# A change to a kernel

A Trainium2 kernel in raw Bass. Each change is traced through the code before it is run; then its result is given, and at the end why.

## The inputs

From the reference program:

~~~python
kernel_name = 'mk_decoder_preln_d1_seqx_r4_9ad3fe'
~~~

The reference program's inputs, by name, type and shape:

~~~text
x: float32 [16, 128, 256]
ctx_1024: float32 [16, 128, 256]
L0_attn_latent_w: float32 [256, 72]
L0_attn_latent_b: float32 [72]
L0_attn_Wd_w: float32 [16, 256, 72]
L0_attn_Wd_b: float32 [16, 72]
L0_attn_out_w: float32 [1152, 256]
L0_attn_out_b: float32 [256]
L0_xattn_w: float32 [1, 1, 256]
L0_xattn_u: float32 [1, 1, 256]
L0_ffn_router_w: float32 [8, 256]
L0_ffn_w_gate: float32 [8, 512, 256]
L0_ffn_w_up: float32 [8, 512, 256]
L0_ffn_w_down: float32 [8, 256, 512]
~~~

## The kernel

This version passes the check below. Parts that the changes do not touch are left out, as marked.

~~~python
import numpy as np
import concourse.bass as bass
from concourse import mybir
from contextlib import ExitStack
B, T, C = 16, 128, 256
H, L = 16, 72
NE, F = 8, 512
GB = 4
# ... lines 9 to 14 stand in the diff
    def add(self, make, *waits, sig=True):
        need = {}
        for w in waits:
            if w is None:
                continue
            s, v = w
            need[id(s)] = (s, max(v, need.get(id(s), (s, 0))[1]))
        for s, v in need.values():
            if self.met.get(id(s), 0) < v:
                self.met[id(s)] = v
                self.ops.append(("wait", s, v))
        if sig:
            self.count += 1
        self.ops.append(("do", make, self.sem if sig else None))
        return (self.sem, self.count)
    def dma(self, make, sem, total, *waits):
        self.add(make, *waits, sig=False)
        self.ops[-1] = ("dma", make, sem)
        return (sem, total)
    def play(self, eng):
        for kind, a, b in self.ops:
            if kind == "wait":
                eng.wait_ge(a, b)
            elif kind == "dma":
                a(eng).then_inc(b, 16)
            else:
# ... lines 41 to 47 stand in the diff
    ALU = mybir.AluOpType
    ACT = mybir.ActivationFunctionType
    AX = mybir.AxisListType
    ctx = ExitStack()
    with ctx:
        def sb(name, shape, dt=fp32, stack=ctx):
            return stack.enter_context(nc.sbuf_tensor(name, shape, dt))
        def sem(name):
            return ctx.enter_context(nc.semaphore(name))
# ... lines 57 to 81 stand in the diff
        KT = [sb(f"KT{i}", [L, 2, 512], f32r, s1) for i in range(2)]
        V = [sb(f"V{i}", [128, 2, GB, L], f32r, s1) for i in range(2)]
        Vf = sb("Vf", [128, GB, L], fp32, s1)
        qT = [sb(f"qT{i}", [L, 2, 4, 512], f32r, s1) for i in range(2)]
        Ow = sb("Ow", [L, 2, H, C], f32r, s1)
        Lw = sb("Lw", [128, 2, 2, L], f32r, s1)
        obr = sb("obr", [1, 2, C], f32r, s1)
        onr = sb("onr", [1, 128], f32r, s1)
        EB = [sb(f"EB{i}", [128, 4, 128], fp32, s1) for i in range(2)]
        PT = sb("PT", [128, 2, 512], f32r, s1)
        ZT = sb("ZT", [L, 2, 512], f32r, s1)
        maskr = sb("maskr", [128, 4, 128], f32r, s1)
        identr = sb("identr", [128, 128], f32r, s1)
# ... lines 95 to 103 stand in the diff
        off = [0]
        def piece(n):
            off[0] += n
            return small[:, off[0] - n:off[0]]
        mv1 = piece(32).rearrange("p (b s) -> p b s", s=2)
        st = piece(24).rearrange("p (b s) -> p b s", s=6)
        rs1 = piece(16)
        ve = piece(16)
        tt = piece(16)
        mv2 = piece(8).rearrange("p (b s) -> p b s", s=2)
        rs2 = piece(4)
        nr = piece(4)
        mr = piece(4)
        NM = [piece(4) for _ in range(2)]
        SM = [piece(4) for _ in range(2)]
        lbc = piece(1)
        lbb = piece(L)
        wdb_s = piece(H)
        xws = piece(2)
        xus = piece(2)
        ew = piece(2)
        rwf = piece(16)
        rt = piece(14 * 32).rearrange("p (n b e) -> p n b e", n=14, e=NE)
# ... lines 127 to 137 stand in the diff
        x_in = []
        rWd = arena[:, 0:2304].rearrange("p (k h l) -> p k h l", k=2, h=H)
        rOw = raw[:, :].rearrange("p (h c) -> p h c", h=H)
        rLw = arena[:, 2304:2304 + 2 * L].rearrange("p (k l) -> p k l", k=2)
        def load_x(g):
            x_in.append(SP.dma(lambda e: e.dma_start(X[:, GB * g:GB * g + GB, :], xv[:, GB * g:GB * g + GB, :]), s_x[g], 16))
        load_x(0)
        n_small = 0
        for dst, src in ((lbc[0:L, :], lb.rearrange("(l a) -> l a", a=1)),
                         (lbb, lb.rearrange("(a l) -> a l", a=1).broadcast_to([128, L])),
                         (wdb_s[0:L, :], wdb), (xws, xw), (xus, xu), (rwf, rw),
                         (obf[0:1, :], ob.rearrange("(a c) -> a c", a=1)), (rLw, lw)):
            n_small += 16
# ... lines 151 to 160 stand in the diff
        mf = EX[:, 0:2, :].rearrange("p a (b s) -> p (a b) s", s=128)
        t = PL.add(lambda e: e.memset(mf, 0.0))
# ... lines 163 to 169 stand in the diff
                yield
                t = DVE.add(lambda e: e.tensor_tensor(tt[:, 0:n], y, y, ALU.mult), t)
                t = DVE.add(lambda e: e.scalar_tensor_tensor(out=tt[:, 0:n], in0=tt[:, 0:n], scalar=-0.5, in1=v, op0=ALU.mult, op1=ALU.mult), t)
                t = DVE.add(lambda e: e.scalar_tensor_tensor(out=y, in0=tt[:, 0:n], scalar=1.5, in1=y, op0=ALU.add, op1=ALU.mult), t)
            return t
        def stats(b0, mv, y, *waits):
            ts = [DVE.add(lambda e, b=b: e.bn_stats(st[:, b, :], X[:, b0 + b, :]), *waits) for b in range(2)]
            yield
            ts += [DVE.add(lambda e, b=b: e.bn_stats(st[:, b, :], X[:, b0 + b, :]), *waits) for b in range(2, 4)]
            yield
            for b in range(GB):
                t = DVE.add(lambda e, b=b: e.bn_aggr(mv[:, b, :], st[:, b, :]), ts[b])
            t = DVE.add(lambda e: e.tensor_scalar(ve[:, 0:GB], mv[:, :, 1], EPS, None, ALU.add), t)
            return (yield from rsqrt(ve[:, 0:GB], y, GB, t))
        def split(hi, lo, src, *waits):
            a = SC.add(lambda e: e.activation(hi, src, ACT.Copy), *waits)
            return a, DVE.add(lambda e: e.tensor_tensor(lo, src, hi.bitcast(fp32), ALU.subtract), a)
        def split_bias(hi, lo, src, bias, *waits):
            a = SC.add(lambda e: e.activation(hi, src, ACT.Identity, bias=bias), *waits)
            return a, DVE.add(lambda e: e.scalar_tensor_tensor(out=lo, in0=src, scalar=bias, in1=hi.bitcast(fp32),
                                                               op0=ALU.add, op1=ALU.subtract), a)
        def mm3(o, lt, rt_, start, stop, *waits, skip=False):
            for n, (a, b) in enumerate(((0, 0), (0, 1), (1, 0))):
                r = PE.add(lambda e, a=a, b=b, s=start and n == 0, z=stop and n == 2:
                           e.matmul(o, lt(a), rt_(b), start=s, stop=z, skip_group_check=skip),
                           *(waits if n == 0 else ()), sig=stop and n == 2)
            return r
        state = {"tr": [None, None], "xn": None}
        def tr_free():
            return state["tr"]
        lw_ok = split(Lw[:, 0], Lw[:, 1], rLw, small_in)
# ... lines 201 to 206 stand in the diff
        wdb_ok = DVE.add(lambda e: e.tensor_scalar(wdb_s[0:L, :], wdb_s[0:L, :], 0.25, None, ALU.mult), small_in)
        def d0_fill():
            d = []
            for k in range(2):
                d.append(PL.add(lambda e, k=k: e.tensor_scalar(D0[:, k, :], arena[:, 0:517], ew[:, k:k + 1], None, ALU.add), ew_ok, zero_ok))
            t = None
            for k in range(2):
                t = PL.add(lambda e, k=k: e.memset(D0[:, k, 0:517:129], 0.0), d[k])
            return t
        ln1 = {}
        last_q = {}
        kv = {}
        def ln1_stats(g):
            ln1[g] = yield from stats(GB * g, mv1[:, GB * g:GB * g + GB, :], rs1[:, GB * g:GB * g + GB], x_in[g])
        def transposed(dst, w_free, *more):
            done = []
            for k in range(2):
                for b in range(GB):
                    p = PE.add(lambda e, b=b, k=k: e.transpose(TR[:, 128 * b:128 * b + 128], XN[:, b, 128 * k:128 * k + 128], ident[:, :]),
                               state["xn"], ident_ok, *tr_free(), sig=b == GB - 1)
                r = split(dst[:, 0, k, :], dst[:, 1, k, :], TR[:, :], p, w_free, *more)
                state["tr"] = list(r)
                done += r
                yield
            state["xn_free"] = p
            return done
# ... lines 233 to 239 stand in the diff
            state["xn"] = t
        def stage_a(g):
            yield from normalise(GB * g, mv1[:, GB * g:GB * g + GB, :], rs1[:, GB * g:GB * g + GB], ln1[g])
            yield
            xnT = xnTs[g % 2]
            xt = yield from transposed(xnT, last_q.get(g - 2))
            xt_ok[g] = xt
            i = g % 2
            old = kv_free.get(g - 2, ())
            for k in range(2):
                p = mm3(QB[0:L, :], lambda a, k=k: Lw[:, a, k, :], lambda a, k=k: xnT[:, a, k, :], k == 0, k == 1,
                        *xt, *lw_ok, *state.get("qb", ()))
            kt = split_bias(KT[i][:, 0, :], KT[i][:, 1, :], QB[0:L, :], lbc[0:L, :], p, *old)
            state["qb"] = kt
            yield
            for b in range(GB):
                if b == 2:
                    yield
                for k in range(2):
                    p = mm3(TR[:, L * b:L * b + L], lambda a, k=k, b=b: xnT[:, a, k, 128 * b:128 * b + 128],
# ... lines 260 to 272 left out
        def q_head(hg, j, bank=None):
# ... lines 274 to 290 left out
        ar = {"f": (), "s": None}
# ... lines 292 to 295 left out
        def stage_w(g, k):
# ... lines 297 to 302 left out
            a1 = SC.add(lambda e: e.activation(epv, tv, ACT.Exp), p, zero_ok, *ar["f"])
            a2 = SC.add(lambda e: e.activation(cuv, tv, ACT.Exp, bias=xus[:, k:k + 1]), small_in)
            d1 = DVE.add(lambda e: e.tensor_tensor(evv, tv, epv, ALU.mult), a1, a2)
            d2 = DVE.add(lambda e: e.tensor_tensor(cwv, tv, cuv, ALU.mult), a2)
# ... lines 307 to 312 left out
            p1 = PL.add(lambda e: e.tensor_tensor(cuv, cuv, fwd(FA), ALU.add), f1, a2, d2)
            p2 = PL.add(lambda e: e.tensor_tensor(cuv, cuv, bwd(FB), ALU.add), f2, p1)
# ... lines 315 to 370 left out
        def stage_o(n):
            g, hq, b = unit(n)
            o = PO[:, b // 2, 256 * (b % 2):256 * (b % 2) + 256]
            if hq == 0:
                for a in range(2):
                    PE.add(lambda e, a=a: e.matmul(o, onr[:, :], obr[:, a, :], start=a == 0 and b % 2 == 0, stop=False, skip_group_check=True),
                           on_ok, *ob_ok, state.get("o_free"), sig=False)
            for j in range(4):
                h = 4 * hq + j
                p = mm3(o, lambda a, j=j: ZT[:, a, 128 * j:128 * j + 128], lambda a, h=h: Ow[:, a, h, :], False, j == 3,
                        *z_ok[n], *ow_ok[hq], skip=True)
            o_done[n] = p
        ev_ = {}
        def e_add(g):
            v = X[:, GB * g:GB * g + GB, :]
            t = DVE.add(lambda e: e.tensor_tensor(v, PO[:, :, :].rearrange("p a (b c) -> p (a b) c", b=2), v, ALU.add),
                        o_done[16 * g + 15], state["xn"])
            state["o_free"] = t
            ev_["x1"] = t
        def e_ln2(g):
            t = yield from stats(GB * g, mv2, rs2, ev_["x1"], ev_.get("nr_free"))
            a = DVE.add(lambda e: e.tensor_scalar(nr, rs2, -1.0, None, ALU.mult), t)
            ev_["nr"] = DVE.add(lambda e: e.tensor_tensor(mr, mv2[:, :, 0], rs2, ALU.mult), t)
# ... lines 394 to 400 stand in the diff
            ev_["d"] = DVE.add(lambda e: e.scalar_tensor_tensor(out=EX[:, :, :].rearrange("p b c -> p (b c)"),
                                                                in0=EX[:, :, :].rearrange("p b c -> p (b c)"), scalar=1.0,
                                                                in1=WKd[:, :, :].rearrange("p b c -> p (b c)"), op0=ALU.add, op1=ALU.mult),
                               a, wk_ok["d"])
            wk_free["d"] = ev_["d"]
        def e_rec(g, b):
            r = DVE.add(lambda e: e.reciprocal(EX[:, b, :], EX[:, b, :]), ev_["d"])
            p = PL.add(lambda e: e.tensor_tensor(EX[:, b, :], EX[:, b, :], WKn[:, b, :], ALU.mult), r, wk_ok["n"])
            wk_free["n"] = p
            ev_["x2"] = PL.add(lambda e: e.tensor_tensor(X[:, GB * g + b, :], X[:, GB * g + b, :], EX[:, b, :], ALU.add), p, ev_["nr_free"])
# ... lines 411 to 432 stand in the diff
            m1, i1, z1, m2, i2, z2 = (
                red[:, 0, 0:4], red[:, 1, 0:4], red[:, 2, 0:4], red[:, 3, 0:4], red2[:, 0, 0:4], red2[:, 1, 0:4])
            add = DVE.add
            def tt_(o, p, q, op, *w):
                return add(lambda e: e.tensor_tensor(o, p, q, op), *w)
            def stt(o, p, sc, q, op0, op1, *w):
                return add(lambda e: e.scalar_tensor_tensor(out=o, in0=p, scalar=sc, in1=q, op0=op0, op1=op1), *w)
            n_abs = add(lambda e: e.tensor_scalar(ab, s, -1.0, None, ALU.mult), ev_["lg"], ev_.get("router"))
            n_abs = tt_(ab, ab, s, ALU.max, n_abs)
            t = add(lambda e: e.tensor_reduce(m1, s, AX.X, ALU.max), ev_["lg"])
            yield
            ta = tt_(a1, s, bc(m1), ALU.is_lt, t)
            ta = stt(key, a1, float(NE), ios, ALU.mult, ALU.add, ta, ios_ok)
            ta = add(lambda e: e.tensor_reduce(i1, key, AX.X, ALU.min), ta)
            ta = tt_(oh1, ios, bc(i1), ALU.is_equal, ta)
            ts2 = stt(s2, oh1, -3.0e38, s, ALU.mult, ALU.add, ta)
            def gate(m, sc, oh, z, e_, *w):
                f = tt_(a1, ab, bc(m), ALU.max, *w)
                d = tt_(dlt, bc(m), s, ALU.subtract, *w)
                f = stt(keep, a1, 0.02, dlt, ALU.mult, ALU.is_ge, f, d)
                yield
                d = tt_(m8, sc, bc(m), ALU.subtract, *w)
                x_ = SC.add(lambda e: e.activation(e_, m8, ACT.Exp), d)
                yield
                f = tt_(e_, e_, keep, ALU.mult, x_, f)
                f = add(lambda e: e.tensor_reduce(z, e_, AX.X, ALU.add), f)
                return add(lambda e: e.reciprocal(z, z), f)
            yield
            z1_ok = yield from gate(m1, s, oh1, z1, e1, t, n_abs, ta)
            yield
            t = add(lambda e: e.tensor_reduce(m2, s2, AX.X, ALU.max), ts2)
            tb = tt_(a1, s2, bc(m2), ALU.is_lt, t, z1_ok)
            tb = stt(key, a1, float(NE), ios, ALU.mult, ALU.add, tb)
            tb = add(lambda e: e.tensor_reduce(i2, key, AX.X, ALU.min), tb)
            tb = tt_(oh2, ios, bc(i2), ALU.is_equal, tb)
# ... lines 468 to 478 stand in the diff
        run_all(ln1_stats(0))
        wd_ok = [SC.add(lambda e: e.activation(Wd[:, 0], rWd, ACT.Copy, scale=0.25), wd_in)]
        wd_ok.append(DVE.add(lambda e: e.scalar_tensor_tensor(out=Wd[:, 1].rearrange("p k h l -> p (k h l)"),
                                                              in0=rWd.rearrange("p k h l -> p (k h l)"), scalar=0.25,
                                                              in1=Wd[:, 0].bitcast(fp32).rearrange("p k h l -> p (k h l)"),
                                                              op0=ALU.mult, op1=ALU.subtract), wd_ok[0]))
        run_all(stage_a(0))
        zero_ok = PL.add(lambda e: e.memset(arena[:, :], 0.0), *wd_ok, *lw_ok)
        d0_ok = d0_fill()
        for j in range(4):
            state["q" + YB.name] = state.get("q" + YB.name, ())
            q_head(0, j, YB if j % 2 else None)
        ow_ok, z_first = [], state["q" + YB.name]
        def split_ow():
# ... lines 493 to 506 stand in the diff
                yield
            if g:
                yield from e_second(g - 1)
# ... lines 510 to 522 stand in the diff
            yield from e_sig(g)
            yield
# ... lines 525 to 548 stand in the diff
            for _ in range(k):
                if next(work, 0) == 0:
                    return
                used[-1] += 1
        for n in range(NU + 3):
            state["step"] = n
            if n in (0, 19, 35, 51):
                assert next(work, 0) == 0, "side work is left over"
                work = side(n // 16)
                used.append(0)
# ... lines 559 to 562 left out
            turn()
            if n >= 3:
                stage_o(n - 3)
            turn(2)
            if n < NU:
                stage_n(n)
            if n // 4 + 1 < 4 * NG and n < NU:
                q_head(n // 4 + 1, n % 4)
# ... lines 571 to 643 stand in the diff
        def _(eng):
            SP.play(eng)
        @block.tensor
        def _(eng):
            PE.play(eng)
        @block.vector
        def _(eng):
            DVE.play(eng)
        @block.scalar
        def _(eng):
            SC.play(eng)
        @block.gpsimd
        def _(eng):
            PL.play(eng)
def _lay(inputs):
    g = {k: np.asarray(v) for k, v in inputs.items()}
    wg = g["L0_ffn_w_gate"].transpose(0, 2, 1).reshape(NE, 2, 128, F).transpose(0, 2, 1, 3).reshape(NE, 128, 2 * F)
    wu = g["L0_ffn_w_up"].transpose(0, 2, 1).reshape(NE, 2, 128, F).transpose(0, 2, 1, 3).reshape(NE, 128, 2 * F)
    wn = g["L0_ffn_w_down"].transpose(0, 2, 1).reshape(NE, 4, 128, C).transpose(0, 2, 1, 3).reshape(NE, 128, 4 * C)
    a = {
        "x": g["x"], "ctxin": g["ctx_1024"],
        "lw": g["L0_attn_latent_w"].reshape(2, 128, L).transpose(1, 0, 2),
        "lb": g["L0_attn_latent_b"],
        "wd": g["L0_attn_Wd_w"].reshape(H, 2, 128, L).transpose(2, 1, 0, 3),
        "wdb": g["L0_attn_Wd_b"].T,
        "ow": g["L0_attn_out_w"].reshape(H, L, C).transpose(1, 0, 2),
        "ob": g["L0_attn_out_b"],
        "xw": g["L0_xattn_w"].reshape(2, 128).T,
        "xu": g["L0_xattn_u"].reshape(2, 128).T,
        "rw": g["L0_ffn_router_w"].T.reshape(2, 128, NE).transpose(1, 0, 2).reshape(128, 2 * NE),
        "wf": np.concatenate([wg, wu, wn], axis=2),
    }
    return {k: np.ascontiguousarray(v) for k, v in a.items()}
def kernel(**inputs):
    import concourse.bacc as bacc
    from concourse.bass_utils import run_bass_kernel_spmd as run
    nc = bacc.Bacc("TRN2", target_bir_lowering=False, num_devices=1)
# ... lines 681 to 686 stand in the diff
~~~

## The check

Each version is built for the chip and then run in the instruction-level simulator with its race detector on. The run must end, and the outputs must be finite and agree with the reference within bounds. A version can fail by a data race, a semaphore race, a deadlock, NaN or inf, wrong values, a read of memory that it has not written, or a refusal by the build. The simulator fills memory that was never written with NaN and refuses most reads of bytes that still belong to an earlier tile.

## Change 1, to the kernel above

~~~diff
--- before.py
+++ after.py
@@ -9,6 +9,12 @@
 NG = B // GB
 NU = NG * 16
 EPS = 1e-5
+TN = B * T
+TW = 256
+CAP = TN + TW
+NT = (2 * TN + NE * (TW - 1)) // TW
+RW = C + 2
+NOWHERE = 1 << 20
 class Queue:
     def __init__(self, sem):
         self.sem, self.count, self.ops, self.met = sem, 0, [], {}
@@ -41,7 +47,7 @@
                 i = a(eng)
                 if b is not None:
                     i.then_inc(b, 1)
-def build(nc, x, ctxin, lw, lb, wd, wdb, ow, ob, xw, xu, rw, wf, out):
+def build(nc, x, ctxin, lw, lb, wd, wdb, ow, ob, xw, xu, rw, wf, out, xs):
     fp32 = mybir.dt.float32
     f32r = mybir.dt.float32r
     i32 = mybir.dt.int32
@@ -57,25 +63,27 @@
         PE, DVE, SC, PL = (Queue(sem(n)) for n in ("s_pe", "s_dve", "s_act", "s_pool"))
         SP = Queue(sem("s_sp"))
         X = sb("X", [128, B, C])
-        XN = sb("XN", [128, GB, C])
+        XN = sb("XN", [128, GB, RW])
         EX = sb("EX", [128, GB, C])
         WKn = sb("WKn", [128, GB, C])
         WKd = sb("WKd", [128, GB, C])
         arena = sb("arena", [128, 3072])
         D0 = sb("D0", [128, 2, 517])
         ident = sb("ident", [128, 128])
-        small = sb("small", [128, 1100])
+        small = sb("small", [128, 1794])
         rwr = sb("rwr", [128, 2, 2, NE], f32r)
-        LG = sb("LG", [128, B, NE])
-        DW = sb("DW", [128, B, NE])
+        LG = sb("LG", [128, GB, NE])
+        xnTb = sb("xnTb", [128, 2, 2, 512], f32r)
+        Utr = sb("Utr", [128, 128], f32r)
+        onem = sb("onem", [128, 128], f32r)
+        Mr = sb("Mr", [128, GB, NE], f32r)
+        SL = sb("SL", [128, NG, 2, GB], i32)
+        PI = sb("PI", [1, NE + 2 * NT], i32)
         with ExitStack() as s0:
             raw = sb("raw", [L, H * C], fp32, s0)
-        with ExitStack() as s0:
-            sb("pad16", [128, 4096], fp32, s0)
-            xnTb = sb("xnTb", [128, 2, 2, 512], f32r, s0)
-            cxa = sb("cxa", [128, 2048], fp32, s0)
+        cxa = sb("cxa", [128, 2048])
         CX = cxa[:, 0:1024].rearrange("p (b c) -> p b c", b=GB)
-        XT2 = [sb(f"XT2_{g}", [128, 2, 2, 512], f32r) for g in range(NG)]
+        XT3 = sb("XT3", [128, 2, 2, 512], f32r)
         s1 = ExitStack()
         xnTa = sb("xnTa", [128, 2, 2, 512], f32r, s1)
         Wd = sb("Wd", [128, 2, 2, H, L], f32r, s1)
@@ -95,9 +103,14 @@
         s1.close()
         xnTs = [xnTa, xnTb]
         WF = [sb(f"WF{i}", [128, 2, 3072], f32r) for i in range(2)]
+        WR = [sb(f"WR{i}", [128, 3072]) for i in range(2)]
+        XG = [sb(f"XG{i}", [128, 2, RW]) for i in range(3)]
+        GT = [sb(f"GT{i}", [128, 2, 2, TW], f32r) for i in range(2)]
         SG = [sb(f"SG{i}", [128, 512]) for i in range(2)]
         HF = [sb(f"HF{i}", [128, 512]) for i in range(2)]
-        HR = [sb(f"HR{i}", [128, 2, 512], f32r) for i in range(3)]
+        HR = [sb(f"HR{i}", [128, 2, 4, TW], f32r) for i in range(2)]
+        Y = [sb(f"Y{i}", [128, 2, C]) for i in range(2)]
+        ZF = sb("ZF", [128, 2, RW])
         P = [ctx.enter_context(nc.psum_tensor(f"P{i}", [128, 512], fp32)) for i in range(6)]
         PO = ctx.enter_context(nc.psum_tensor("PO", [128, 2, 512], fp32))
         QB, SB, PTB, YB, TR = P[0], [P[1], P[2]], P[3], P[4], P[5]
@@ -127,11 +140,23 @@
         io = piece(32).rearrange("p (b e) -> p b e", e=NE)
         pos = piece(8)
         obf = piece(256)
-        assert off[0] <= 1100
+        RUN = piece(5 * NE).rearrange("p (b e) -> p b e", e=NE)
+        ecap = piece(NE)
+        tok = piece(B)
+        jio = piece(NT)
+        big = piece(NT * NE).rearrange("p (j e) -> p j e", e=NE)
+        big2 = piece(NT * NE).rearrange("p (j e) -> p j e", e=NE)
+        pl = piece(16 * NE).rearrange("p (n e) -> p n e", e=NE)
+        pj = piece(8 * NT).rearrange("p (n j) -> p n j", j=NT)
+        assert off[0] <= 1794
         s_x = [sem(f"s_x{g}") for g in range(NG)]
         s_c = sem("s_c")
         s_w = [sem(f"s_w{i}") for i in range(6)]
-        s_f = sem("s_f")
+        s_sc = sem("s_sc")
+        s_fill = sem("s_fill")
+        s_wf = [[sem(f"s_wf{i}_{k}") for k in range(3)] for i in range(2)]
+        s_xg = [sem(f"s_xg{i}") for i in range(3)]
+        s_add = sem("s_add")
         s_out = sem("s_out")
         xv = x.rearrange("b t c -> t b c")
         cv = ctxin.rearrange("b t c -> t b c")
@@ -151,10 +176,9 @@
             small_in = SP.dma(lambda e, d=dst, s=src: e.dma_start(d, s), s_w[0], n_small)
         small_in = (s_w[0], n_small)
         wd_in = SP.dma(lambda e: e.dma_start(rWd, wd), s_w[1], 16)
-        ctx_in = [SP.dma(lambda e: e.dma_start(CX, cv[:, 0:GB, :]), s_c, 16)]
+        ow_in = SP.dma(lambda e: e.dma_start(rOw, ow), s_w[2], 16)
         for g in range(1, NG):
             load_x(g)
-        ow_in = SP.dma(lambda e: e.dma_start(rOw, ow), s_w[2], 16)
         t = PL.add(lambda e: e.memset(ident[:, :], 0.0))
         ident_ok = PL.add(lambda e: e.affine_select(out=ident[:, :], in_=ident[:, :], compare_op=ALU.not_equal, fill=1.0,
                                                     base=0, pattern=[[-1, 128]], channel_multiplier=1), t)
@@ -163,7 +187,14 @@
         mask_f = PL.add(lambda e: e.affine_select(out=mf, in_=mf, compare_op=ALU.is_ge, fill=-float(2.0 ** 100),
                                                   base=0, pattern=[[0, 4], [-1, 128]], channel_multiplier=1), t)
         iota_ok = PL.add(lambda e: e.iota(io.bitcast(i32), pattern=[[0, GB], [1, NE]], base=0, channel_multiplier=0))
-        on_f = PL.add(lambda e: e.memset(XN[0:1, 0, 0:128], 1.0))
+        ut_f = EX[:, 2, 0:128]
+        t = PL.add(lambda e: e.memset(ut_f, 1.0))
+        ut_ok = PL.add(lambda e: e.affine_select(out=ut_f, in_=ut_f, compare_op=ALU.is_gt, fill=0.0, base=0,
+                                                 pattern=[[1, 128]], channel_multiplier=-1), t)
+        on_f = PL.add(lambda e: e.memset(XN[:, 0, 0:128], 1.0))
+        PL.add(lambda e: e.iota(tok.bitcast(i32), pattern=[[T, B]], base=0, channel_multiplier=1))
+        PL.add(lambda e: e.iota(pl[:, 0, :].bitcast(i32), pattern=[[CAP, NE]], base=0, channel_multiplier=0))
+        idx_ok = PL.add(lambda e: e.iota(pj[:, 0, :].bitcast(i32), pattern=[[1, NT]], base=0, channel_multiplier=0))
         def rsqrt(v, y, n, *waits):
             t = DVE.add(lambda e: e.tensor_scalar(y.bitcast(i32), v.bitcast(i32), -0.5, 1597463007.0, ALU.mult, ALU.add), *waits)
             for _ in range(3):
@@ -201,6 +232,8 @@
         rw_ok = split(rwr[:, 0], rwr[:, 1], rwf.rearrange("p (k e) -> p k e", k=2), small_in)
         idr_ok = SC.add(lambda e: e.activation(identr[:, :], ident[:, :], ACT.Copy), ident_ok)
         mask_ok = SC.add(lambda e: e.activation(maskr[:, :, :], mf, ACT.Copy), mask_f)
+        utr_ok = SC.add(lambda e: e.activation(Utr[:, :], ut_f, ACT.Copy), ut_ok)
+        onem_ok = SC.add(lambda e: e.activation(onem[:, :], XN[:, 0, 0:128], ACT.Copy), on_f)
         on_ok = SC.add(lambda e: e.activation(onr[:, :], XN[0:1, 0, 0:128], ACT.Copy), on_f)
         ob_ok = split(obr[:, 0, :], obr[:, 1, :], obf[0:1, :], small_in)
         ew_ok = SC.add(lambda e: e.activation(ew, xws, ACT.Exp), small_in)
@@ -233,7 +266,7 @@
         state["xn_free"] = on_ok
         def normalise(b0, mv, y, *waits):
             for b in range(GB):
-                t = DVE.add(lambda e, b=b: e.tensor_scalar(XN[:, b, :], X[:, b0 + b, :], mv[:, b, 0:1], y[:, b:b + 1],
+                t = DVE.add(lambda e, b=b: e.tensor_scalar(XN[:, b, 0:C], X[:, b0 + b, :], mv[:, b, 0:1], y[:, b:b + 1],
                                                            ALU.subtract, ALU.mult), state["xn_free"], *waits)
                 if b == 1:
                     yield
@@ -394,7 +427,7 @@
         def e_sig(g):
             for b in range(GB):
                 a = SC.add(lambda e, b=b: e.activation(EX[:, b, :], X[:, GB * g + b, :], ACT.Exp, bias=mr[:, b:b + 1], scale=nr[:, b:b + 1]),
-                           ev_["nr"], mask_ok, ev_.get("x2"))
+                           ev_["nr"], mask_ok, utr_ok, ev_.get("x2"))
                 if b == 1:
                     yield
             ev_["nr_free"] = a
@@ -411,22 +444,21 @@
         def e_ln3(g):
             t = yield from stats(GB * g, mv2, rs2, ev_["x2"], ev_["nr_free"])
             yield from normalise(GB * g, mv2, rs2, t)
-        xt2_ok = {}
         def e_xt(g):
             yield
-            w = {2: last_q.get(3), 3: state["cx_free"]}.get(g)
-            xt2_ok[g] = yield from transposed(XT2[g], w, *ow_ok[3])
+            xt3 = yield from transposed(XT3, ev_.get("xt3_free"), *ow_ok[3])
             yield
             for b in range(GB):
                 for k in range(2):
-                    p = mm3(TR[:, NE * b:NE * b + NE], lambda a, k=k, b=b: XT2[g][:, a, k, 128 * b:128 * b + 128],
-                            lambda a, k=k: rwr[:, a, k, :], k == 0, k == 1, *xt2_ok[g], *rw_ok, *tr_free())
-            t = DVE.add(lambda e: e.tensor_copy(LG[:, GB * g:GB * g + GB, :], TR[:, 0:GB * NE].rearrange("p (b e) -> p b e", e=NE)), p)
+                    p = mm3(TR[:, NE * b:NE * b + NE], lambda a, k=k, b=b: XT3[:, a, k, 128 * b:128 * b + 128],
+                            lambda a, k=k: rwr[:, a, k, :], k == 0, k == 1, *xt3, *rw_ok, *tr_free())
+            ev_["xt3_free"] = p
+            t = DVE.add(lambda e: e.tensor_copy(LG[:, :, :], TR[:, 0:GB * NE].rearrange("p (b e) -> p b e", e=NE)), p, ev_.get("router"))
             state["tr"] = [t, None]
             ev_["lg"] = t
         dw_ok = {}
         def router(g):
-            s = LG[:, GB * g:GB * g + GB, :]
+            s = LG[:, :, :]
             ab, a1, keep, key, oh1, s2, e1, e2, m8, dlt, oh2, k2, red, red2 = (rt[:, i] for i in range(14))
             def bc(a):
                 return a.unsqueeze(2).broadcast_to([128, GB, NE])
@@ -468,11 +500,83 @@
             yield
             z2_ok = yield from gate(m2, s2, oh2, z2, e2, t, tb)
             yield
-            c = tt_(oh1, oh1, bc(z1), ALU.mult, z1_ok, ts2)
-            d = tt_(oh2, oh2, bc(z2), ALU.mult, z2_ok)
-            dw_ok[g] = ev_["router"] = tt_(DW[:, GB * g:GB * g + GB, :], oh1, oh2, ALU.add, c, d)
+            yield
+            m = tt_(Mr[:, :, :], oh1, oh2, ALU.add, tb, ta, ev_.get("m_free"))
+            PE.add(lambda e: e.matmul(TR[:, 0:32], Utr[:, :], Mr[:, :, :].rearrange("p b e -> p (b e)"), start=True, stop=True),
+                   m, utr_ok, *tr_free(), sig=False)
+            p = PE.add(lambda e: e.matmul(TR[:, 32:64], onem[:, :], Mr[:, :, :].rearrange("p b e -> p (b e)"), start=True, stop=True),
+                       onem_ok)
+            ev_["m_free"] = p
+            before = TR[:, 0:32].rearrange("p (b e) -> p b e", e=NE)
+            count = TR[:, 32:64].rearrange("p (b e) -> p b e", e=NE)
+            yield
+            t = add(lambda e: e.tensor_copy(RUN[:, 0, :], RUN[:, 4, :]), ev_["run"], p)
+            for b in range(GB):
+                t = tt_(RUN[:, b + 1, :], RUN[:, b, :], count[:, b, :], ALU.add, t)
+            ev_["run"] = t
+            yield
+            t = tt_(key, before, RUN[:, 0:4, :], ALU.add, t)
+            state["tr"] = [t, None]
+            c = tt_(a1, oh1, key, ALU.mult, t, z2_ok)
+            c = add(lambda e: e.tensor_reduce(m1, a1, AX.X, ALU.add), c)
+            c = add(lambda e: e.tensor_copy(SL[:, g, 0, :], m1), c)
+            yield
+            d = tt_(a1, oh2, key, ALU.mult, c)
+            d = add(lambda e: e.tensor_reduce(m1, a1, AX.X, ALU.add), d)
+            d = add(lambda e: e.tensor_copy(SL[:, g, 1, :], m1), d)
+            k1 = add(lambda e: e.tensor_copy(XN[:, :, C:C + 1].rearrange("p b a -> p (b a)").bitcast(i32), tok[:, GB * g:GB * g + GB].bitcast(i32)),
+                     idx_ok, state["xn"])
+            k2_ = add(lambda e: e.tensor_copy(XN[:, :, C + 1:C + 2].rearrange("p b a -> p (b a)"), z1), state["xn"])
+            yield
+            yield from scatter(g, 0, c, k1, k2_)
+            for _ in range(6 if g < NG - 1 else 0):
+                yield
+            k2_ = add(lambda e: e.tensor_copy(XN[:, :, C + 1:C + 2].rearrange("p b a -> p (b a)"), z2), (s_sc, sc_n[0]))
+            ev_["router"] = k2_
+            yield
+            yield from scatter(g, 1, d, k2_)
+            state["xn_free"] = (s_sc, sc_n[0])
+        sc_n = [0]
+        def scatter(g, side_, *waits):
+            for b in range(GB):
+                sc_n[0] += 16
+                PL.dma(lambda e, b=b: e.indirect_dma_start(xs, bass.IndirectOffsetOnAxis(ap=SL[:, g, side_, b:b + 1], axis=0), XN[:, b, :], None),
+                       s_sc, sc_n[0], *waits)
+                if b % 2:
+                    yield
+        def plan():
+            add = DVE.add
+            nf, tl, te, one = (pl[0:1, i, :] for i in range(1, 5))
+            fj, eid, base, rs, un, tmp = (pj[0:1, i, :] for i in range(6))
+            add(lambda e: e.tensor_copy(PI[0:1, 0:NE], RUN[0:1, 4, :]), ev_["run"])
+            add(lambda e: e.memset(one, 1.0))
+            t = add(lambda e: e.scalar_tensor_tensor(out=nf, in0=RUN[0:1, 4, :], scalar=float(TW - 1), in1=ecap[0:1, :], op0=ALU.add, op1=ALU.subtract))
+            t = add(lambda e: e.tensor_copy(tl.bitcast(i32), nf), t)
+            t = add(lambda e: e.tensor_scalar(tl.bitcast(i32), tl.bitcast(i32), 8, None, ALU.logical_shift_right), t)
+            t = add(lambda e: e.tensor_copy(nf, tl.bitcast(i32)), t)
+            te_ok = add(lambda e: e.tensor_tensor_scan(te, one, nf, 0.0, ALU.mult, ALU.add), t)
+            tb = te.unsqueeze(1).broadcast_to([1, NT, NE])
+            jb = jio[0:1, :].unsqueeze(2).broadcast_to([1, NT, NE])
+            ge_ok = add(lambda e: e.tensor_tensor(big[0:1], tb, jb, ALU.is_le), te_ok)
+            t1 = add(lambda e: e.tensor_reduce(eid, big[0:1], AX.X, ALU.add), ge_ok)
+            t2 = add(lambda e: e.tensor_tensor(big2[0:1], big[0:1], tb, ALU.mult), ge_ok)
+            t3 = add(lambda e: e.tensor_reduce(base, big2[0:1], AX.X, ALU.max), t2)
+            t4 = add(lambda e: e.tensor_scalar(un, eid, float(NE), None, ALU.is_ge), t1)
+            t5 = add(lambda e: e.tensor_scalar(eid, eid, float(NE - 1), None, ALU.min), t4)
+            ie = add(lambda e: e.tensor_copy(PI[0:1, NE:NE + NT], eid), t5)
+            t6 = add(lambda e: e.tensor_tensor(tmp, jio[0:1, :], base, ALU.subtract), t3)
+            t6 = add(lambda e: e.tensor_scalar(tmp, tmp, float(TW), None, ALU.mult), t6)
+            t6 = add(lambda e: e.scalar_tensor_tensor(out=rs, in0=eid, scalar=float(CAP), in1=tmp, op0=ALU.mult, op1=ALU.add), t6)
+            t7 = add(lambda e: e.tensor_scalar(tmp, rs, -1.0, RUN[0:1, 4, NE - 1:NE], ALU.mult, ALU.add), t6)
+            t7 = add(lambda e: e.tensor_tensor(tmp, tmp, un, ALU.mult), t7)
+            t7 = add(lambda e: e.tensor_tensor(rs, rs, tmp, ALU.add), t7)
+            return ie, add(lambda e: e.tensor_copy(PI[0:1, NE + NT:NE + 2 * NT], rs), t7)
         ios = piece(32).rearrange("p (b e) -> p b e", e=NE)
         ios_ok = DVE.add(lambda e: e.tensor_copy(ios, io.bitcast(i32)), iota_ok)
+        DVE.add(lambda e: e.tensor_copy(ecap, pl[:, 0, :].bitcast(i32)), idx_ok)
+        DVE.add(lambda e: e.tensor_copy(jio, pj[:, 0, :].bitcast(i32)), idx_ok)
+        ev_["run"] = DVE.add(lambda e: e.tensor_copy(RUN[:, 4, :], pl[:, 0, :].bitcast(i32)), idx_ok)
+        ctx_in = []
         def run_all(it):
             for _ in it:
                 pass
@@ -493,14 +597,10 @@
             for h in range(0, H, 4):
                 ow_ok.append(split(Ow[:, 0, h:h + 4, :], Ow[:, 1, h:h + 4, :], rOw[:, h:h + 4, :], ow_in))
                 yield
-        wf_in, wf_ok = {}, {}
-        wfv = arena[:, 0:3072]
-        def load_wf(e_):
-            wf_in[e_] = SP.dma(lambda e: e.dma_start(wfv, wf[e_]), s_f, 16 * (e_ + 1),
-                               *(ar["f"] if e_ == 0 else wf_ok[e_ - 1]))
         def side(g):
             if g == 0:
                 yield from split_ow()
+                ctx_in.append(SP.dma(lambda e: e.dma_start(CX, cv[:, 0:GB, :]), s_c, 16, *[t for pair in ow_ok for t in pair]))
             if g + 1 < NG:
                 yield from ln1_stats(g + 1)
                 yield from stage_a(g + 1)
@@ -510,13 +610,8 @@
             if g < NG:
                 yield from stage_w(g, 0)
                 yield from stage_w(g, 1)
-                if g == NG - 1:
-                    load_wf(0)
             if g:
-                if g < NG:
-                    yield from e_third(g - 1)
-                else:
-                    yield from e_third(g - 1)
+                yield from e_third(g - 1)
         def e_second(g):
             yield from e_ln2(g)
             yield
@@ -525,24 +620,14 @@
             for b in range(GB):
                 e_rec(g, b)
                 yield
+        ov = out.rearrange("b t c -> t b c")
+        out_ok = []
         def e_third(g):
+            out_ok.append(SP.dma(lambda e: e.dma_start(ov[:, GB * g:GB * g + GB, :], X[:, GB * g:GB * g + GB, :]), s_out, 16 * (g + 1), ev_["x2"]))
             yield from e_ln3(g)
-            while g == 2 and state["step"] < 60:
-                yield
             yield from e_xt(g)
             yield
             yield from router(g)
-        ffn_last, wparts = {}, {}
-        def split_wf(e_):
-            i = e_ % 2
-            ww = (wf_in[e_], last_q[NG - 1] if e_ == 0 else att_done[0], *(att_done if e_ == 1 else ()), ffn_last.get(e_ - 2))
-            parts = []
-            for a, b in ((0, 1024), (1024, 2048), (2048, 3072)):
-                h = DVE.add(lambda e, a=a, b=b: e.tensor_copy(WF[i][:, 0, a:b], wfv[:, a:b]), *ww)
-                q = DVE if e_ == 0 else PL
-                parts.append(q.add(lambda e, a=a, b=b: e.tensor_tensor(WF[i][:, 1, a:b], wfv[:, a:b], WF[i][:, 0, a:b].bitcast(fp32), ALU.subtract), h))
-            wf_ok[e_] = (h, parts[-1])
-            return parts
         work = iter(())
         used = []
         def turn(k=1):
@@ -571,73 +656,124 @@
             turn(1)
             if 2 <= n < NU + 2:
                 stage_y(n - 2)
+            turn()
             if n >= 18 and (n - 2) % 16 == 0:
                 e_add((n - 2) // 16 - 1)
-            if n == 65:
-                wparts[0] = split_wf(0)
         att_done = (o_done[NU - 1], (SC.sem, SC.count), (DVE.sem, DVE.count), (PL.sem, PL.count))
-        GP, UP = [P[0], P[1]], [P[2], P[3]]
-        units = [(e_, tc, fc) for e_ in range(NE) for tc in range(NG) for fc in range(4)]
-        gu_done, g_read, h_ok, hr_free, sg_free, comb = {}, {}, {}, {}, {}, {}
-        def obank(t):
-            return PO[:, t // 2, 256 * (t % 2):256 * (t % 2) + 256]
-        def up_stage(u):
-            e_, tc, fc = units[u]
-            w = WF[e_ % 2]
-            i, r = u % 2, u % 3
+        assert next(work, 0) == 0
+        for _ in side(NG):
+            pass
+        e_ok, r_ok = plan()
+        GP, UP, TG = [P[0], P[1]], [P[2], P[3]], P[4]
+        outr = out.rearrange("b t c -> (b t) c")
+        fill_f = PL.add(lambda e: e.memset(ZF[:, :, :], 0.0), *att_done)
+        fill_ok = PL.add(lambda e: e.memset(ZF[:, :, C:C + 1].bitcast(i32), NOWHERE), fill_f)
+        parts = ((0, 1024), (1024, 2048), (2048, 3072))
+        w_in, w_ok, w_free, raw_free = {}, {}, {}, {}
+        xg_in, gt_ok, gt_free, xg_free = {}, {}, {}, {}
+        g_read, h_ok, h_free, o_read, y_ok, up_done = {}, {}, {}, {}, {}, {}
+        def load_w(j):
+            i = j % 2
+            def make(e, k):
+                a, b = parts[k]
+                if k == 0:
+                    make.v = e.value_load(PI[0:1, NE + j:NE + j + 1], min_val=0, max_val=NE - 1)
+                return e.dma_start(WR[i][:, a:b], wf[bass.ds(make.v, 1), :, a:b].rearrange("a p n -> (a p) n"))
+            for k in range(3):
+                w_in[j, k] = SP.dma(lambda e, k=k: make(e, k), s_wf[i][k], 16 * (j // 2 + 1), e_ok, *att_done, *raw_free.get(j - 2, ()))
+        def load_xg(j):
+            i = j % 3
+            def make(e):
+                v = e.value_load(PI[0:1, NE + NT + j:NE + NT + j + 1], min_val=0, max_val=NE * CAP - TW)
+                return e.dma_start(XG[i][:, :, :], xs[bass.ds(v, TW), :].rearrange("(a p) c -> p a c", p=128))
+            xg_in[j] = SP.dma(make, s_xg[i], 16 * (j // 3 + 1), r_ok, (s_sc, sc_n[0]), (s_fill, 16 * NE), *att_done, *xg_free.get(j - 3, ()))
+        def fill(k):
+            def make(e):
+                v = e.value_load(PI[0:1, k:k + 1], min_val=k * CAP, max_val=k * CAP + TN)
+                return e.dma_start(xs[bass.ds(v, TW), :].rearrange("(p a) c -> p a c", a=2), ZF[:, :, :])
+            SP.dma(make, s_fill, 16 * (k + 1), e_ok, fill_ok)
+        def split_w(j):
+            i = j % 2
+            done, ends = [], []
+            for k, (a, b) in enumerate(parts):
+                h = SC.add(lambda e, a=a, b=b: e.activation(WF[i][:, 0, a:b], WR[i][:, a:b], ACT.Copy), w_in[j, k], w_free.get(j - 2))
+                q = PL if k == 2 else DVE
+                t = q.add(lambda e, a=a, b=b: e.tensor_tensor(WF[i][:, 1, a:b], WR[i][:, a:b], WF[i][:, 0, a:b].bitcast(fp32), ALU.subtract), h)
+                w_ok[j, k] = (h, t)
+                ends += [h, t]
+                yield
+            raw_free[j] = ends
+        def turn_x(j):
+            for k in range(2):
+                for a in range(2):
+                    p = PE.add(lambda e, k=k, a=a: e.transpose(TG[:, 256 * k + 128 * a:256 * k + 128 * a + 128],
+                                                               XG[j % 3][:, a, 128 * k:128 * k + 128], ident[:, :]),
+                               xg_in[j], *gt_ok.get(j - 1, ()), sig=k + a == 2)
+            o = GT[j % 2]
+            gt_ok[j] = split(o[:, 0, :, :], o[:, 1, :, :], TG[:, :].rearrange("p (k t) -> p k t", k=2), p, up_done.get(j - 2))
+        def up_half(j, n):
+            w, x_ = WF[j % 2], GT[j % 2]
             gate = w[:, :, 0:1024].rearrange("p a (k f) -> p a k f", k=2)
             up = w[:, :, 1024:2048].rearrange("p a (k f) -> p a k f", k=2)
-            extra = att_done if u < 3 else ()
-            for k in range(2):
-                p1 = mm3(GP[i][:, :], lambda a, k=k: gate[:, a, k, 128 * fc:128 * fc + 128], lambda a, k=k: XT2[tc][:, a, k, :],
-                         k == 0, k == 1, wparts[e_][0], *xt2_ok[tc], *g_read.get(u - 2, ()), *extra)
-            for k in range(2):
-                p2 = mm3(UP[i][:, :], lambda a, k=k: up[:, a, k, 128 * fc:128 * fc + 128], lambda a, k=k: XT2[tc][:, a, k, :],
-                         k == 0, k == 1, wparts[e_][1])
-            a = SC.add(lambda e: e.activation(SG[i][:, :], GP[i][:, :], ACT.Silu), p1, *g_read.get(u - 2, ()), *extra)
-            d = DVE.add(lambda e: e.tensor_tensor(HF[i][:, :], SG[i][:, :], UP[i][:, :], ALU.mult), a, p2, *h_ok.get(u - 2, ()), *extra)
+            u = 2 * j + n
+            res = []
+            for bank, m, k0 in ((GP[n], gate, 0), (UP[n], up, 1)):
+                for q in range(2):
+                    fc = 2 * n + q
+                    for k in range(2):
+                        p = mm3(bank[:, TW * q:TW * q + TW], lambda a, k=k, fc=fc, m=m: m[:, a, k, 128 * fc:128 * fc + 128],
+                                lambda a, k=k: x_[:, a, k, :], k == 0, k == 1, *w_ok[j, k0], *gt_ok[j], *g_read.get(u - 2, ()))
+                res.append(p)
+            up_done[j] = p
+            i = n
+            a = SC.add(lambda e: e.activation(SG[i][:, :], GP[n][:, :], ACT.Silu), res[0], *g_read.get(u - 2, ()))
+            d = DVE.add(lambda e: e.tensor_tensor(HF[i][:, :], SG[i][:, :], UP[n][:, :], ALU.mult), a, res[1], *h_ok.get(u - 2, ()))
             g_read[u] = (a, d)
-            hi = SC.add(lambda e: e.activation(HR[r][:, 0, :], HF[i][:, :], ACT.Copy), d, hr_free.get(u - 3))
-            lo = DVE.add(lambda e: e.tensor_tensor(HR[r][:, 1, :], HF[i][:, :], HR[r][:, 0, :].bitcast(fp32), ALU.subtract), hi)
-            h_ok[u] = (hi, lo)
-        def down_stage(u):
-            e_, tc, fc = units[u]
-            m, i = u // 4, u % 3
-            dn = WF[e_ % 2][:, :, 2048:3072].rearrange("p a (f d) -> p a f d", f=4)
-            for t in range(GB):
-                p = mm3(obank(t), lambda a, t=t: HR[i][:, a, 128 * t:128 * t + 128], lambda a: dn[:, a, fc, :],
-                        fc == 0 and t % 2 == 0, fc == 3 or t == 3, *h_ok[u], wparts[e_][2], *comb.get(m - 1, (state["o_free"],)), skip=True)
-            hr_free[u] = p
-            if fc == 3:
-                ts = []
-                for t in range(GB):
-                    b = GB * tc + t
-                    ts.append(DVE.add(lambda e, t=t, b=b: e.scalar_tensor_tensor(out=X[:, b, :], in0=obank(t), scalar=DW[:, b, e_:e_ + 1],
-                                                                            in1=X[:, b, :], op0=ALU.mult, op1=ALU.add),
-                                      p, dw_ok[tc], ev_["x2"], *comb.get(m - NG, ())))
-                comb[m] = tuple(ts)
-                if tc == NG - 1:
-                    ffn_last[e_] = p
-                if e_ == NE - 1:
-                    ov = out.rearrange("b t c -> t b c")
-                    SP.dma(lambda e: e.dma_start(ov[:, GB * tc:GB * tc + GB, :], X[:, GB * tc:GB * tc + GB, :]), s_out, 16 * (tc + 1), *ts)
-        assert next(work, 0) == 0
-        work = side(NG)
-        used.append(0)
-        for u in range(len(units)):
-            e_, tc, fc = units[u]
-            if tc == 0 and fc == 1 and e_ + 1 < NE:
-                load_wf(e_ + 1)
-            if tc == 1 and fc == 1 and e_ + 1 < NE:
-                wparts[e_ + 1] = split_wf(e_ + 1)
-            turn()
-            up_stage(u)
-            turn()
-            if u > 1:
-                down_stage(u - 2)
-            turn()
-        down_stage(len(units) - 2)
-        down_stage(len(units) - 1)
+            r = HR[j % 2][:, :, 2 * n:2 * n + 2, :]
+            h_ok[u] = split(r[:, 0], r[:, 1], HF[i][:, :].rearrange("p (f t) -> p f t", f=2), d, h_free.get(j - 2))
+        def down(j):
+            dn = WF[j % 2][:, :, 2048:3072].rearrange("p a (f d) -> p a f d", f=4)
+            O = PO[:, j % 2, :]
+            for a_ in range(2):
+                for fc in range(4):
+                    p = mm3(O[:, C * a_:C * a_ + C], lambda a, fc=fc: HR[j % 2][:, a, fc, 128 * a_:128 * a_ + 128], lambda a, fc=fc: dn[:, a, fc, :],
+                            fc == 0, fc == 3, *w_ok[j, 2], *h_ok[2 * j], *h_ok[2 * j + 1], o_read.get(j - 2))
+            h_free[j] = w_free[j] = p
+            for a_ in range(2):
+                t = SC.add(lambda e, a_=a_: e.activation(Y[j % 2][:, a_, :], O[:, C * a_:C * a_ + C], ACT.Copy, scale=XG[j % 3][:, a_, C + 1:C + 2]),
+                           p, (s_add, 32 * (j - 1)) if j > 1 else None)
+            o_read[j] = t
+            for a_ in range(2):
+                PL.dma(lambda e, a_=a_: e.indirect_dma_start(outr, bass.IndirectOffsetOnAxis(ap=XG[j % 3][:, a_, C:C + 1].bitcast(i32), axis=0),
+                                                             Y[j % 2][:, a_, :], None, bounds_check=TN - 1, oob_is_err=False, compute_op=ALU.add),
+                       s_add, 32 * j + 16 * (a_ + 1), t, out_ok[-1], (s_add, 32 * j) if j else None)
+            xg_free[j] = (t, (s_add, 32 * (j + 1)))
+        load_w(0)
+        for k in range(NE):
+            fill(k)
+        load_xg(0)
+        load_w(1)
+        load_xg(1)
+        run_all(split_w(0))
+        turn_x(0)
+        for j in range(NT):
+            nw = split_w(j + 1) if j + 1 < NT else iter(())
+            up_half(j, 0)
+            next(nw, 0)
+            up_half(j, 1)
+            next(nw, 0)
+            next(nw, 0)
+            if j:
+                down(j - 1)
+            run_all(nw)
+            if j + 1 < NT:
+                turn_x(j + 1)
+            if j + 2 < NT:
+                load_w(j + 2)
+                load_xg(j + 2)
+        down(NT - 1)
+        SP.ops.append(("wait", s_add, 32 * NT))
+        SP.ops.append(("wait", s_sc, sc_n[0]))
         SP.ops.append(("wait", s_out, 16 * NG))
         block = ctx.enter_context(nc.Block())
         @block.sync
@@ -681,6 +817,7 @@
     arrays = _lay(inputs)
     args = {n: nc.dram_tensor(n, a.shape, mybir.dt.from_np(a.dtype), kind="ExternalInput").ap() for n, a in arrays.items()}
     out = nc.dram_tensor("out", (B, T, C), mybir.dt.float32, kind="ExternalOutput").ap()
-    build(nc, **args, out=out)
+    xs = nc.dram_tensor("xs", (NE * CAP, RW), mybir.dt.float32, kind="Internal").ap()
+    build(nc, **args, out=out, xs=xs)
     r = run(nc, [arrays], core_ids=[0])
     return r.results[0]["out"]
~~~

### Trace

1. The diff in order.
 - Constants: TN=2048, TW=256, CAP=2304, NT=(4096+2040)//256=23, RW=258. DRAM `xs` is added.
 - SBUF: XN widened, `small` 1794, LG single; new Utr, onem, Mr, SL, PI. cxa and XT3 now overlay raw. FFN buffers WF, WR, XG, GT, HR, Y, ZF follow `s1.close()`.
 - Semaphores: s_sc, s_fill, s_wf, s_xg, s_add replace s_f.
 - The ctx load moves behind `split_ow`. Constants are built in EX and XN and by iota.
 - e_sig waits `utr_ok`. e_xt uses XT3.
 - The router computes slots through TR and scatters rows of XN. `plan` is new.
 - side/e_third store X to `out`; one `turn()` is added.
 - The FFN is rewritten as 23 tiles over P0..P4 and PO.

2. `small`: the visible pieces before RUN sum to 995. The new ones are 40+8+16+23+184+184+128+184=767, giving 1762 against the assert. `ios` adds 32, exactly 1794.

3. SBUF bytes. The permanent part through PI is 66856. cxa and XT3 add 16384, giving 83240. s1 is 8192+18432+8192+4608+1152+32768+32768+1152+2048+512+4096+4096+4096+2048+512=124672, total 207912. The usable space is about 208 KiB, so it fits by about 4,900. The FFN set is 118848, smaller than s1.

4. Does cxa or XT3 clobber raw before it is split? raw is 16384 bytes, and the two new buffers cover it. The ctx load waits every token in `ow_ok`, and XT3's first write waits `*ow_ok[3]`, the last splits on both engines. The second half of cxa is named, if at all, in lines left out.

5. Constants. ut_f keeps 1 where column minus partition is above 0, so the matmul gives a strict prefix over tokens. EX is reused only after `mask_ok, utr_ok`. `onem` reads XN before `on_ok` on the same queue, and `state["xn_free"] = on_ok` holds off normalise.

6. Router. Two matmuls, each a complete start/stop group, fill TR[0:32] and TR[32:64]. The second start clears bits, not data. RUN[4] starts at 2304·e, so `key` is expert base plus rank. z1 and z2 are the weights, placed in column C+1. Rewriting that column waits `(s_sc, sc_n[0])`, the total of all scatters issued so far (64 for g=0). The next four cannot issue until k2_ is done, so later increments cannot fill that count. The next normalise waits `xn_free`, again the full total.

7. Yield budget: e_third now yields 6+4+1+25=36 for g<3. Visible turns are 5 per step, 80 in 16 steps, plus any in left-out lines. stage_w and parts of stage_a are hidden, so the assert cannot be totalled; nothing printed shows an overflow.

8. plan: nf=count+255, shifted by 8, scanned inclusively. eid is the number of `te` at or below j. At most 23 tiles are used. An unused tile reads from RUN[7], rows that `fill` wrote with NOWHERE, at most 7·2304+2048=18176, the declared max. The last partial tile needs at most 255 filler rows, and 256 are filled. Scattered rows lie below the count and filled rows above it, so they are disjoint. `load_xg` waits both s_sc and s_fill at their totals.

9. Output adds: each pair waits `out_ok[-1]` (64 on s_out) and `(s_add, 32 * j)`. Rows inside one tile are different tokens, so no destination is named twice except the dropped ones. Y for tile j waits 32(j−1), which covers the adds of j−2. XG(j+2) waits `xg_free[j-1]`, already set because down(j−1) is emitted before that load.

10. First writes over s1. WR and XG loads carry `*att_done`, and the SC/DVE/PE users follow them by semaphore. PO's last reader, e_add(3) at n=66, lies inside the DVE count of att_done. GP/UP reuse waits `g_read.get(u - 2)`, TG waits `gt_ok.get(j - 1)`, and GT waits `up_done.get(j - 2)`, set for each j when it is asked.

11. WF reuse: is `w_free.get(j - 2)` set when split_w asks for it? The generator evaluates it at each `next`. Iteration j runs up_half(j,0), next, up_half(j,1), next, next, then `down(j - 1)`. The generator is split_w(j+1), so it asks for `w_free.get(j-1)`. Only `h_free[j] = w_free[j] = p` inside down sets that, and down(j−1) has not been emitted at any of the three nexts.
 - j=0: split_w(1) writes WF[1], never used; harmless.
 - j=1: split_w(2) writes WF[0]. w_free is empty, so every part gets None.

12. Does something else order those parts? Parts 0 and 1 (gate, up, columns 0..2047) were read by up_half(0). SC issues part 0 after Silu of (1,0), which waited on PE results later than up_half(0), so those are covered. Part 2 (columns 2048..3071) is the down weights. The third `next` makes SC write `WF[0][:, 0, 2048:3072]` and PL write the low half. Their waits are `w_in[2, 2]` and h. SC is by then past Silu (1,1), which proves PE finished up_half(1,1).

13. down(0) is emitted on PE after up_half(1,1) and reads `dn = WF[0][:, :, 2048:3072]`. Its waits are w_ok[0,2], h_ok[0], h_ok[1] and no o_read, all about tile 0. Nothing makes it wait for tile 2's write, nor the write for it. `w_in[2,2]` depends on raw_free(0), e_ok and att_done, none of which involves down(0). The read and the overwrite are unordered on two engines.

14. Middle trip j=10: split_w(11) part 2 writes WF[1] and asks `w_free.get(9)`, while down(9) comes next; same gap. At j=21 split_w(22) overwrites WF[0] part 2 before down(20). At j=22 `nw` is empty, so nothing is overwritten. The weights differ in value whenever tiles j−1 and j+1 belong to different experts, so wrong values would follow too, but only if the write lands first.

15. Weighing: slot arithmetic, fillers, semaphore totals and space close on printed lines. The WF part 2 overwrite lacks any edge to the preceding tile's down matmuls, from j=1 to j=21. The race detector should report the write on SC (or PL) against PE's read; wrong values are a secondary effect. The forecast is a data race.

Verdict before the run: it fails with a data race (chance of passing: 4 in 100).

### Result

The version failed with a data race.

~~~text
RaceCondition: Single-core race (core 0)
WRITE(WF0) without proper synchronization with prior op READ(WF0) which is PE instruction #2967, but this WRITE is only synchronized with PE instructions through #2952.
Prior Instruction I-4553 :  PE Matmult out=[dt.float32@PO_set+256:[[1024, 128], [1, 256]]] in=[dt.float32r@WF0_set+2048:[[6144, 128], [1, 256]], dt.float32r@HR0_set+1152:[[2048, 128], [1, 128]]] start_tensor_calc=False stop_tensor_calc=False tile_size=(128, 128) tile_position=(0, 0) 
Current Instruction I-9299 : ACT Activation wait:S[s_wf0_2]>=32 out=[dt.float32r@WF0_set+2048:[[6144, 128], [1, 1024]]] in=[dt.float32@WR0_set+2048:[[3072, 128], [1, 1024]], 0, 1, 0] func=ActivationFunctionType.Copy  update:S[s_act]++1
~~~

## Trying a fix

Steps 11 to 13 found this. The prior #2967 is the fifteenth `down(0)` matmul, 15 past #2952, where the writer's PE knowledge ends; `s_wf0_2>=32` marks `split_w(2)` part 2. Dropping the third `next` leaves that part to `run_all(nw)`, after `w_free` is set.

~~~diff
--- before.py
+++ after.py
@@ -763,5 +763,4 @@
             up_half(j, 1)
             next(nw, 0)
-            next(nw, 0)
             if j:
                 down(j - 1)
~~~

Part 2 now asks for `w_free` after `down(j - 1)` has set it, so the SC write waits for the last down matmul and the PL write follows through h. No wait cycle appears: `down(j - 1)` needs only weights split an iteration earlier. Counts and space are unchanged. The remaining risk is a later fault, in the output adds, the unused tiles or the values, that the early stop hid. A pass is likely. Chance of passing: 77 in 100.

The patched version gave wrong values.

~~~text
output 0 (16, 128, 256): relative error 2.747e-02 (under 2e-2 is asked for); farthest at (2, 62, 128): 2.6331093311309814 for 2.863060474395752
~~~

### A second try, on top of the first

The first race is gone; the run ended, so a fault hidden by the early stop shows. The message gives an error of 2.747e-2 and one worst element only. In `down`, the output slice `O[:, C * a_:C * a_ + C]` is evaluated at once, but the lambda reading `128 * a_:128 * a_ + 128` is called by `mm3`'s queued closure only in `play`. By then every loop over `a_` has ended at 1. Both output halves therefore use HR columns 128 to 255: the first 128 tokens of each tile receive the second 128 tokens' products. The change wrote this lambda, binding `fc` but not `a_`. A repair must bind `a_` where the lambda is made. The other printed queued lambdas bind their loop variables or use names that stay fixed.

~~~diff
--- before.py
+++ after.py
@@ -737,5 +737,5 @@
             for a_ in range(2):
                 for fc in range(4):
-                    p = mm3(O[:, C * a_:C * a_ + C], lambda a, fc=fc: HR[j % 2][:, a, fc, 128 * a_:128 * a_ + 128], lambda a, fc=fc: dn[:, a, fc, :],
+                    p = mm3(O[:, C * a_:C * a_ + C], lambda a, fc=fc, a_=a_: HR[j % 2][:, a, fc, 128 * a_:128 * a_ + 128], lambda a, fc=fc: dn[:, a, fc, :],
                             fc == 0, fc == 3, *w_ok[j, 2], *h_ok[2 * j], *h_ok[2 * j + 1], o_read.get(j - 2))
             h_free[j] = w_free[j] = p
~~~

With `a_` bound, each output half multiplies its own 128 tokens, and the scale and token index already use the matching half. No wait, count or buffer changes, and the newly read HR columns are covered by `h_ok[2 * j]` and `h_ok[2 * j + 1]`. A second error in routing or weights could still hide behind the same message, but slots, fillers and weights recount correctly, so a pass is likely. Chance of passing: 91 in 100.

The patched version passed the check.

The run confirms `a_=a_`: the values now agree. The patched version was not run on a chip. The run that passed had both hunks, and each cures its own fault. ACT and PL now write part 2 after the matmuls of `down(j - 1)`, which read the same columns, so the overlap that raced is gone. In the ACT and PL queues part 2 also stands behind that tile's output copies and adds, which the race alone did not require. "needs only weights split an iteration earlier" is false: `down(j - 1)` also waits on `h_ok` and `o_read`, and its weights come from trip j-2 or before the loop.

## Why change 1 failed

First fault: `.get` is evaluated when the generator emits, not when the queue plays, so an unset token becomes no wait at all. Before the change, `ffn_last[e_ - 1]` was set by `down_stage` at `tc == 0` of expert `e_`, before `split_wf(e_ + 1)` asked for it at `tc == 1`.

Second fault: a Python lambda reads a loop variable when it is called, unless the value is bound where the lambda is made, as by a default. `mm3` keeps `lt` uncalled until `play`. The old `down_stage` bound `t=t`; `down` bound only `fc`. This is wrong on every schedule, since the order of the engines plays no part in it.

The first rule comes from the code's own dictionary lookup. A chip is at risk too: the Trainium skill's architecture overview says engines run in parallel unless a semaphore orders them. The second comes from Python's binding of names.

The trace in hindsight. The forecast of a data race was right, decided in steps 11 to 13. Step 12 is false in "past Silu (1,1), which proves PE finished up_half(1,1)": that Silu waits on `res[0]`, the gate result. The later ACT copy into HR waits `d`, which waits `res[1]`.

Step 15 is false in "wrong values are a secondary effect", and what step 14 says of wrong values holds for the overwrite alone. The trace missed the unbound `a_` in `down`. The second run gave wrong values with the race gone, and the patched version, which binds it, passed.

Step 7 rests partly on left-out lines. The column sum in step 2 and the byte sums in step 3 recount correctly.

To carry over. When a software-pipelined emitter looks up a release token with `.get`, check for each call that the entry is already set when that line runs, or that there is no earlier use or another wait already orders it. In the patched version parts 0 and 1 still get no `w_free` token, and are safe because Silu of (j, 0) comes before them on ACT. In deferred lambdas, check that every loop variable is bound.
